# Pivot recurrence of the twisted factorisation in `vectors_and_diffusion`: the forward and backward chains interleaved on the Vector engine with a lagged completion wait

A Trainium2 kernel in raw Bass, reviewed for correctness before it was run.

## The reference

~~~python
import numpy as np
import jax
import jax.numpy as jnp
def _softmax(x, axis=-1):
    return jax.nn.softmax(x, axis=axis)
def _gelu(x):
    return jax.nn.gelu(x, approximate=True)
def _silu(x):
    return jax.nn.silu(x)
def _sigmoid(x):
    return jax.nn.sigmoid(x)
def _layernorm(x, axis=-1, eps=1e-05):
    m = jnp.mean(x, axis=axis, keepdims=True)
    v = jnp.var(x, axis=axis, keepdims=True)
    return (x - m) / jnp.sqrt(v + eps)
def _scatter_add(tgt, idx, src, axis=0):
    return tgt.at[idx].add(src)
def _segment_sum(src, seg, n):
    return jax.ops.segment_sum(src, seg, n)
kernel_name = 'mk_adj_resnorm_d4_adj_r2_e51247'
def setup_inputs(seed: int=0):
    np.random.seed(seed)
    _w = jnp.asarray
    def _rec_inputs():
        import jax
        import jax.numpy as jnp
        _gk = jax.random.key(seed)
        x = -0.000125 + 0.9999 * jax.random.normal(jax.random.fold_in(_gk, 1), (16, 512, 128), jnp.float32)
        _a = jax.random.bernoulli(jax.random.fold_in(_gk, 2), 0.03125, (512, 512))
        _a = jnp.logical_or(_a, jnp.swapaxes(_a, -1, -2))
        _a = jnp.logical_or(_a, jnp.eye(512, dtype=bool))
        _af = _a.astype(jnp.float32)
        _af = _af * jax.random.uniform(jax.random.fold_in(_gk, 3), (512, 512), jnp.float32, 0.05, 0.000488281)
        adj = _af
        return (x, adj)
    x, adj = _rec_inputs()
    def _L0_gnn_setup():
        import jax, jax.numpy as jnp
        import numpy as np
        B, T, D, H = (64, 1024, 128, 128)
        MAX_SKIP = 4
        def _lstm_last(Wih, Whh, bih, bhh, xs):
            N, _, Hd = xs.shape
            bias = bih + bhh
            def step(carry, x_t):
                h, c = carry
                g = x_t @ Wih.T + h @ Whh.T + bias
                i, f, gg, o = jnp.split(g, 4, axis=-1)
                c = jax.nn.sigmoid(f) * c + jax.nn.sigmoid(i) * jnp.tanh(gg)
                h = jax.nn.sigmoid(o) * jnp.tanh(c)
                return ((h, c), None)
            init = (jnp.zeros((N, Hd), xs.dtype), jnp.zeros((N, Hd), xs.dtype))
            (h_last, _), _ = jax.lax.scan(step, init, jnp.swapaxes(xs, 0, 1))
            return h_last
        key = jax.random.key(seed)
        ks = jax.random.split(key, 8)
        s = 0.05
        x = jax.random.normal(ks[0], (B, T, D), jnp.float32)
        adj = jax.random.uniform(ks[1], (T, T), jnp.float32) / T
        Wg0 = jax.random.normal(ks[2], (D, H), jnp.float32) * s
        bg0 = jnp.zeros((H,), jnp.float32)
        Wg1 = jax.random.normal(ks[3], (H, H), jnp.float32) * s
        bg1 = jnp.zeros((H,), jnp.float32)
        Wih = jax.random.normal(ks[4], (MAX_SKIP, 4 * H, H), jnp.float32) * s
        Whh = jax.random.normal(ks[5], (MAX_SKIP, 4 * H, H), jnp.float32) * s
        bih = jax.random.normal(ks[6], (MAX_SKIP, 4 * H), jnp.float32) * s
        bhh = jax.random.normal(ks[7], (MAX_SKIP, 4 * H), jnp.float32) * s
        return dict(x=x, adj=adj, Wg0=Wg0, bg0=bg0, Wg1=Wg1, bg1=bg1, Wih=Wih, Whh=Whh, bih=bih, bhh=bhh)
    _L0_gnn_all = _L0_gnn_setup()
    _L0_gnn_in = {k: v for k, v in _L0_gnn_all.items() if k in ('Wg0', 'bg0', 'Wg1', 'bg1', 'Wih', 'Whh', 'bih', 'bhh')}
    del _L0_gnn_all
    def _L1_gnn_setup():
        import jax, jax.numpy as jnp
        import numpy as np
        N_STEPS = 8
        SPATIAL_SCALE = 1.0
        key = jax.random.key(seed)
        ks = jax.random.split(key, 6)
        B, N, D = (32, 512, 128)
        x = jax.random.normal(ks[0], (B, N, D), dtype=jnp.float32)
        adj_mx = jax.random.uniform(ks[1], (N, N), dtype=jnp.float32) / N
        alpha_train = jnp.ones((N,), dtype=jnp.float32)
        w = jnp.eye(D, dtype=jnp.float32) + 0.01 * jax.random.normal(ks[2], (D, D), dtype=jnp.float32)
        d = jax.random.uniform(ks[3], (D,), dtype=jnp.float32)
        fc_in_w = jax.random.normal(ks[4], (D, D), dtype=jnp.float32) * (1.0 / np.sqrt(D))
        fc_in_b = jnp.zeros((D,), dtype=jnp.float32)
        return {'x': x, 'adj_mx': adj_mx, 'alpha_train': alpha_train, 'w': w, 'd': d, 'fc_in_w': fc_in_w, 'fc_in_b': fc_in_b, 'vt': 0}
    _L1_gnn_all = _L1_gnn_setup()
    _L1_gnn_in = {k: v for k, v in _L1_gnn_all.items() if k in ('alpha_train', 'w', 'd', 'fc_in_w', 'fc_in_b')}
    del _L1_gnn_all
    def _L2_gnn_setup():
        import jax, jax.numpy as jnp
        import numpy as np
        B, N, D_IN, HID, D_OUT = (64, 512, 128, 128, 128)
        key = jax.random.key(seed)
        kf, ka, kw1, kw2 = jax.random.split(key, 4)
        features = jax.random.normal(kf, (B, N, D_IN), dtype=jnp.float32)
        A = jax.random.uniform(ka, (N, N), dtype=jnp.float32)
        A = 0.5 * (A + A.T)
        lim1 = float(np.sqrt(6.0 / (D_IN + HID)))
        lim2 = float(np.sqrt(6.0 / (HID + D_OUT)))
        W1 = jax.random.uniform(kw1, (D_IN, HID), minval=-lim1, maxval=lim1, dtype=jnp.float32)
        b1 = jnp.zeros((HID,), jnp.float32)
        W2 = jax.random.uniform(kw2, (HID, D_OUT), minval=-lim2, maxval=lim2, dtype=jnp.float32)
        b2 = jnp.zeros((D_OUT,), jnp.float32)
        return {'features': features, 'A': A, 'W1': W1, 'b1': b1, 'W2': W2, 'b2': b2}
    _L2_gnn_all = _L2_gnn_setup()
    _L2_gnn_in = {k: v for k, v in _L2_gnn_all.items() if k in ('W1', 'b1', 'W2', 'b2')}
    del _L2_gnn_all
    def _L3_gnn_setup():
        import jax, jax.numpy as jnp
        import numpy as np
        BT, N, D, HEADS, E = (512, 64, 128, 4, 256)
        LRELU_SLOPE = 0.2
        EPS = 1e-08
        key = jax.random.key(seed)
        ks = jax.random.split(key, 8)
        d = D
        return {'H': jax.random.normal(ks[0], (BT, N, d), jnp.float32), 'W_lin': jax.random.normal(ks[1], (d, d), jnp.float32) / np.sqrt(d).astype(np.float32), 'W_val': jax.random.normal(ks[2], (d, d), jnp.float32) / np.sqrt(d).astype(np.float32), 'a': jax.random.normal(ks[3], (HEADS, d // HEADS), jnp.float32), 'W_out': jax.random.normal(ks[4], (d, d), jnp.float32) / np.sqrt(d).astype(np.float32), 'A0': jax.random.uniform(ks[5], (N, N), jnp.float32), 'src': jax.random.randint(ks[6], (E,), 0, N, jnp.int32), 'dst': jax.random.randint(ks[7], (E,), 0, N, jnp.int32)}
    _L3_gnn_all = _L3_gnn_setup()
    _L3_gnn_in = {k: v for k, v in _L3_gnn_all.items() if k in ('W_lin', 'W_val', 'a', 'W_out', 'src', 'dst')}
    del _L3_gnn_all
    return {'x': x, 'adj': adj, 'L0_gnn_Wg0': _L0_gnn_in['Wg0'], 'L0_gnn_bg0': _L0_gnn_in['bg0'], 'L0_gnn_Wg1': _L0_gnn_in['Wg1'], 'L0_gnn_bg1': _L0_gnn_in['bg1'], 'L0_gnn_Wih': _L0_gnn_in['Wih'], 'L0_gnn_Whh': _L0_gnn_in['Whh'], 'L0_gnn_bih': _L0_gnn_in['bih'], 'L0_gnn_bhh': _L0_gnn_in['bhh'], 'L1_gnn_alpha_train': _L1_gnn_in['alpha_train'], 'L1_gnn_w': _L1_gnn_in['w'], 'L1_gnn_d': _L1_gnn_in['d'], 'L1_gnn_fc_in_w': _L1_gnn_in['fc_in_w'], 'L1_gnn_fc_in_b': _L1_gnn_in['fc_in_b'], 'L2_gnn_W1': _L2_gnn_in['W1'], 'L2_gnn_b1': _L2_gnn_in['b1'], 'L2_gnn_W2': _L2_gnn_in['W2'], 'L2_gnn_b2': _L2_gnn_in['b2'], 'L3_gnn_W_lin': _L3_gnn_in['W_lin'], 'L3_gnn_W_val': _L3_gnn_in['W_val'], 'L3_gnn_a': _L3_gnn_in['a'], 'L3_gnn_W_out': _L3_gnn_in['W_out'], 'L3_gnn_src': _L3_gnn_in['src'], 'L3_gnn_dst': _L3_gnn_in['dst']}
def reference(x, adj, L0_gnn_Wg0, L0_gnn_bg0, L0_gnn_Wg1, L0_gnn_bg1, L0_gnn_Wih, L0_gnn_Whh, L0_gnn_bih, L0_gnn_bhh, L1_gnn_alpha_train, L1_gnn_w, L1_gnn_d, L1_gnn_fc_in_w, L1_gnn_fc_in_b, L2_gnn_W1, L2_gnn_b1, L2_gnn_W2, L2_gnn_b2, L3_gnn_W_lin, L3_gnn_W_val, L3_gnn_a, L3_gnn_W_out, L3_gnn_src, L3_gnn_dst):
    import jax
    import jax.numpy as jnp
    def _L0_gnn_ref(x, adj, Wg0, bg0, Wg1, bg1, Wih, Whh, bih, bhh):
        import jax, jax.numpy as jnp
        import numpy as np
        B, T, D, H = (64, 1024, 128, 128)
        MAX_SKIP = 4
        def _lstm_last(Wih, Whh, bih, bhh, xs):
            N, _, Hd = xs.shape
            bias = bih + bhh
            def step(carry, x_t):
                h, c = carry
                g = x_t @ Wih.T + h @ Whh.T + bias
                i, f, gg, o = jnp.split(g, 4, axis=-1)
                c = jax.nn.sigmoid(f) * c + jax.nn.sigmoid(i) * jnp.tanh(gg)
                h = jax.nn.sigmoid(o) * jnp.tanh(c)
                return ((h, c), None)
            init = (jnp.zeros((N, Hd), xs.dtype), jnp.zeros((N, Hd), xs.dtype))
            (h_last, _), _ = jax.lax.scan(step, init, jnp.swapaxes(xs, 0, 1))
            return h_last
        h = jax.nn.relu(jnp.einsum('ts,bsh->bth', adj, x @ Wg0 + bg0))
        h = jax.nn.relu(jnp.einsum('ts,bsh->bth', adj, h @ Wg1 + bg1))
        Bv, Tv, Hd = h.shape
        for p in range(1, MAX_SKIP + 1):
            nw = Tv // p
            wins = h[:, :nw * p, :].reshape(Bv * nw, p, Hd)
            last = _lstm_last(Wih[p - 1], Whh[p - 1], bih[p - 1], bhh[p - 1], wins)
            idx = jnp.arange(nw) * p + (p - 1)
            h = h.at[:, idx, :].set(last.reshape(Bv, nw, Hd))
        return h
    def _L1_gnn_ref(x, adj_mx, alpha_train, w, d, fc_in_w, fc_in_b, vt):
        import jax, jax.numpy as jnp
        import numpy as np
        N_STEPS = 8
        SPATIAL_SCALE = 1.0
        x0 = jax.lax.stop_gradient(x)
        h = jnp.einsum('bnd,ed->bne', x, fc_in_w) + fc_in_b
        alph = jax.nn.sigmoid(alpha_train)[:, None]
        d_clamped = jnp.clip(d, 0.0, 1.0)
        w_eff = w * d_clamped @ w.T
        dt = jnp.float32(SPATIAL_SCALE / N_STEPS)
        def euler_step(h, _):
            ax = jnp.einsum('nm,bmd->bnd', adj_mx, h)
            f = alph * 0.5 * (ax - h) + h @ w_eff - h + x0
            return (h + dt * f, None)
        h, _ = jax.lax.scan(euler_step, h, None, length=N_STEPS)
        return h
    def _L2_gnn_ref(features, A, W1, b1, W2, b2):
        import jax, jax.numpy as jnp
        import numpy as np
        B, N, D_IN, HID, D_OUT = (64, 512, 128, 128, 128)
        deg = jnp.sum(A, axis=0) + jnp.sum(A, axis=1) - jnp.diagonal(A)
        d_inv_sqrt = jnp.where(deg > 0, jax.lax.rsqrt(deg), 0.0)
        L = jnp.diag(deg) - A
        L_norm = d_inv_sqrt[:, None] * L * d_inv_sqrt[None, :]
        _, U = jnp.linalg.eigh(L_norm)
        agg = jnp.einsum('mn,bnd->bmd', U.T, features)
        h = jax.nn.relu(agg @ W1 + b1)
        out = h @ W2 + b2
        return jnp.einsum('nm,bmd->bnd', U, out)
    def _L3_gnn_ref(H, W_lin, W_val, a, W_out, A0, src, dst):
        import jax, jax.numpy as jnp
        import numpy as np
        BT, N, D, HEADS, E = (512, 64, 128, 4, 256)
        LRELU_SLOPE = 0.2
        EPS = 1e-08
        bt, n, d = H.shape
        h, dh = a.shape
        Xq = (H @ W_lin.T).reshape(bt, n, h, dh)
        Xv = (H @ W_val.T).reshape(bt, n, h, dh)
        Qs = Xq[:, src]
        Kt = Xq[:, dst]
        e = jnp.einsum('behd,hd->beh', jax.nn.leaky_relu(Qs + Kt, LRELU_SLOPE), a)
        e = e + jnp.log(A0[src, dst] + EPS)[None, :, None]
        e_t = e.transpose(1, 0, 2)
        m = jax.ops.segment_max(e_t, src, num_segments=n)
        ex = jnp.exp(e_t - m[src])
        denom = jax.ops.segment_sum(ex, src, num_segments=n)
        attn = ex / denom[src]
        Vt = Xv[:, dst].transpose(1, 0, 2, 3)
        Y = jax.ops.segment_sum(attn[..., None] * Vt, src, num_segments=n)
        Y = Y.transpose(1, 0, 2, 3).reshape(bt, n, d)
        return Y @ W_out.T
    x = _layernorm(x + _L0_gnn_ref(x, adj, L0_gnn_Wg0, L0_gnn_bg0, L0_gnn_Wg1, L0_gnn_bg1, L0_gnn_Wih, L0_gnn_Whh, L0_gnn_bih, L0_gnn_bhh), axis=-1)
    x = _layernorm(x + _L1_gnn_ref(x, adj, L1_gnn_alpha_train, L1_gnn_w, L1_gnn_d, L1_gnn_fc_in_w, L1_gnn_fc_in_b, 0), axis=-1)
    x = _layernorm(x + _L2_gnn_ref(x, adj, L2_gnn_W1, L2_gnn_b1, L2_gnn_W2, L2_gnn_b2), axis=-1)
    x = _layernorm(x + _L3_gnn_ref(x, L3_gnn_W_lin, L3_gnn_W_val, L3_gnn_a, L3_gnn_W_out, adj, L3_gnn_src, L3_gnn_dst), axis=-1)
    return x
_drawn_inputs = setup_inputs
def setup_inputs(seed=0):
    import zlib
    import numpy as np
    out = dict(_drawn_inputs(seed))
    spreads = {'L0_gnn_bg0': (0.0, 0.8),
     'L0_gnn_bg1': (0.0, 0.8),
     'L1_gnn_alpha_train': (1.0, 0.6),
     'L1_gnn_fc_in_b': (0.0, 0.1),
     'L2_gnn_b1': (0.0, 0.1),
     'L2_gnn_b2': (0.0, 0.1)}
    factors = {'L0_gnn_Wg0': 8.0, 'L0_gnn_Wg1': 6.73, 'L0_gnn_Wih': 3.879, 'L0_gnn_Whh': 8.0}
    for name, (base, spread) in spreads.items():
        noise = np.random.default_rng([zlib.crc32(name.encode()), seed]).standard_normal(out[name].shape)
        drawn = base * np.exp(spread * noise) if base else spread * noise
        out[name] = jnp.asarray(drawn.astype(out[name].dtype))
    for name, factor in factors.items():
        out[name] = (out[name] * factor).astype(out[name].dtype)
    return out
~~~

## The kernel before

This version passed the check below.

Parts that the change does not touch are left out, as marked.

~~~python
from contextlib import ExitStack
import concourse.bass as bass
import numpy as np
from concourse import mybir
F32 = mybir.dt.float32
I32 = mybir.dt.int32
ALU = mybir.AluOpType
ACT = mybir.ActivationFunctionType
AX = mybir.AxisListType
ds = bass.ds
P = 128
N = 512
C = N // P
B = 16
D = 128
TINY = 1e-30
HOUSE = N - 2
class Link:
    def __init__(self, eng, sem, lag=0):
        self.eng, self.sem, self.lag, self.n = eng, sem, lag, 0
    def __call__(self, ins):
        self.n += 1
        ins.then_inc(self.sem, 1)
        if self.n > self.lag:
            self.eng.wait_ge(self.sem, self.n - self.lag)
    def start(self, ins):
        self.n += 1
        ins.then_inc(self.sem, 1)
    def wait(self, back=0):
        self.eng.wait_ge(self.sem, self.n - back)
    def flush(self):
        self.eng.wait_ge(self.sem, self.n)
    def now(self, ins):
        self.n += 1
        ins.then_inc(self.sem, 1)
        self.flush()
    def restart(self):
        self.eng.sem_clear(self.sem)
        self.n = 0
def magnitude(dve, out, x):
    return dve.scalar_tensor_tensor(out=out, in0=x, scalar=-1.0, in1=x, op0=ALU.mult, op1=ALU.max)
def take(eng, sem, n=1):
    eng.wait_ge(sem, n)
    eng.sem_inc(sem, -n)
def allocators(nc, ctx):
    def sb(name, shape, dt=F32):
        return ctx.enter_context(nc.sbuf_tensor(name, shape, dt))
    def ps(name, shape, dt=F32):
        return ctx.enter_context(nc.psum_tensor(name, shape, dt))
    def sem(name):
        return ctx.enter_context(nc.semaphore(name))
    return sb, ps, sem
def laplacian(nc, k, adj):
    with ExitStack() as ctx:
# ... lines 55 to 66 left out
        row_ready = sem("row_ready")
        dve_link = sem("lap_dve_link")
        pool_link = sem("lap_pool_link")
        block = ctx.enter_context(nc.Block())
# ... lines 71 to 74 left out
        def _(pool):
            link = Link(pool, pool_link)
            link(pool.memset(k.ones[:], 1.0))
            pool.affine_select(out=k.ident[:], in_=k.ones[:], compare_op=ALU.is_equal, fill=0.0, base=0,
# ... lines 79 to 103 left out
        def _(dve):
            link = Link(dve, dve_link)
            rows, cols, diag, good, deg, root, inv, tmp = (sums[:, i, :] for i in range(8))
            dve.wait_ge(adj_loaded, 16)
# ... lines 108 to 123 left out
            dve.wait_ge(root_ready, 1)
            link(dve.reciprocal(inv, root))
            link(dve.tensor_tensor(inv, inv, deg, ALU.mult))
            link(dve.tensor_tensor(root, root, inv, ALU.add))
            link(dve.tensor_scalar(root, root, 0.5, None, ALU.mult))
            link(dve.reciprocal(inv, root))
            link(dve.tensor_tensor(inv, inv, good, ALU.mult))
            for c in range(C):
# ... lines 132 to 139 left out
            for c in range(C):
                here = k.neg[:, c, c * P:(c + 1) * P]
                link(dve.scalar_tensor_tensor(out=here, in0=k.ident[:], scalar=tmp[:, c:c + 1], in1=here,
                                              op0=ALU.mult, op1=ALU.add))
NB = 32
def tridiagonal(nc, k):
    with ExitStack() as ctx:
        sb, ps, sem = allocators(nc, ctx)
        BF16 = mybir.dt.bfloat16
        PARTS = 3
        A = sb("A", [P, C, N])
# ... lines 151 to 202 left out
        change_ready = sem("change_ready")
        dve_link = sem("tri_dve_link")
        act_link = sem("tri_act_link")
        pool_link = sem("tri_pool_link")
        block = ctx.enter_context(nc.Block())
        sgn, q, nb, half, tau, tau2, hk, v1, tv1 = (sc[:, i:i + 1] for i in range(9))
        HALF = NB // 2
        def wv(c, h=NB):
            return vwv[:, c, 0:h, 1:3]
        def window(c, start):
            return vwv[:, c].rearrange("p j t -> p (j t)")[:, start:start + 4 * NB]
        def pairs(ap, h=NB):
            return ap[:, 0:2 * h].rearrange("p (j t) -> p j t", t=2)
        def steps_of(steps):
            return ((0, HALF, HALF), (HALF, steps - HALF, NB))
        def panels(eng, panel):
            for c0 in range(C):
# ... lines 220 to 223 left out
        def flat(ap):
            return ap.rearrange("p c o -> p (c o)")
        @block.gpsimd
        def _(pool):
            link = Link(pool, pool_link)
            link(pool.memset(below[:], 1.0))
            link(pool.affine_select(out=first[:], in_=below[:], compare_op=ALU.is_equal, fill=0.0, base=-1,
# ... lines 231 to 284 left out
        def _(act):
            link = Link(act, act_link)
            act.wait_ge(set_up, 5)
            act.nop().then_inc(v_kept, 1)
            def panel(c0, base, steps):
                v = xezv[:, 3, c0:C]
                with act.Fori(0, steps) as j:
                    row = base + j
                    take(act, sums_ready)
                    act.activation(root[:], square, ACT.Sqrt, bias=tiny[:]).then_inc(root_ready, 1)
                    take(act, tau_ready)
                    act.copy(vwv[:, c0:C, ds(j, 1), 0:3:2].rearrange("p c o t -> p c (o t)"),
                             v.unsqueeze(2).broadcast_to([P, C - c0, 2])).then_inc(v_spread, 1)
                    link(act.activation(k.off[:, ds(row, 1)], nb, ACT.Copy, scale=-1.0))
                    link(act.copy(k.tau[:, ds(row, 1)], tau))
                    link(act.copy(k.refl[:, c0:C, ds(row, 1)], v.unsqueeze(2)))
                    act.nop().then_inc(v_kept, 1)
                    link.restart()
                take(act, turned_ready)
                act.copy(wv_t[:, c0 * P:N], change[:, 1, c0 * P:N]).then_inc(sides_ready, 1)
            panels(act, panel)
        @block.vector
        def _(dve):
            link = Link(dve, dve_link)
            dve.wait_ge(set_up, 5)
            link(dve.tensor_scalar(A[:], k.neg[:], -1.0, None, ALU.mult))
            link(dve.memset(xezv[:], 0.0))
            link.restart()
            def panel(c0, base, steps):
                n = C - c0
# ... lines 315 to 317 left out
                a_parts = [parts[:, i, c0:C, o:N] for i in range(PARTS)]
                def scaled(out, h, row):
                    return dve.tensor_tensor(out[:, c0:C, 0:2 * h].rearrange("p c (j t) -> p c j t", t=2),
                                             vwv[:, c0:C, 0:h, 0:2],
                                             pairs(row, h).unsqueeze(1).broadcast_to([P, n, h, 2]), ALU.mult)
                link.start(dve.memset(vwv[:], 0.0))
                link.start(dve.tensor_copy(e, flat(first[:, c0:C, ds(base, 1)])))
                link.start(dve.tensor_tensor(x, flat(A[:, c0:C, ds(base, 1)]), flat(below[:, c0:C, ds(base, 1)]), ALU.mult))
                link(dve.tensor_copy(a_parts[0], a))
                dve.nop().then_inc(grown, 1)
# ... lines 328 to 331 left out
                dve.nop().then_inc(panel_clear, 1)
                link.restart()
                def step(j, h):
                    row = base + j
                    link.start(dve.tensor_tensor(xx[:, :, c0:C], xezv[:, 0:2, c0:C],
                                                 xezv[:, 0:1, c0:C].broadcast_to([P, 2, n]), ALU.mult))
# ... lines 338 to 347 left out
                    link.start(dve.tensor_scalar(sgn, alpha, 0.0, 0.5, ALU.is_ge, ALU.subtract))
                    link(dve.reciprocal(q, root[:]))
                    link.start(dve.tensor_scalar(q, q, square, root[:], ALU.mult, ALU.add))
                    take(dve, coef_ready)
# ... lines 352 to 364 left out
                    link.wait(1)
                    link.start(dve.reciprocal(tau, half))
                    link.wait(1)
                    link.start(dve.tensor_reduce(corr[:, c0:C], prod[:, c0:C, 0:2 * h], AX.X, ALU.add))
# ... lines 369 to 373 left out
                    link.wait(3)
                    link.start(dve.tensor_tensor(ae[:, c0:C], flat(A[:, c0:C, ds(row + 1, 1)]), corr[:, c0:C], ALU.subtract))
                    link.wait(2)
                    link.start(dve.scalar_tensor_tensor(out=z, in0=v, scalar=tv1, in1=e, op0=ALU.mult, op1=ALU.subtract))
# ... lines 378 to 386 left out
                    link.start(dve.scalar_tensor_tensor(out=tp[:, c0:C], in0=p[:, c0:C], scalar=tau,
                                                        in1=flat(below[:, c0:C, ds(row, 1)]), op0=ALU.mult, op1=ALU.mult))
                    link(dve.tensor_copy(e, flat(first[:, c0:C, ds(row + 1, 1)])))
                    link.start(dve.scalar_tensor_tensor(out=base_x[:, c0:C], in0=tp[:, c0:C], scalar=v1, in1=ae[:, c0:C],
                                                        op0=ALU.mult, op1=ALU.subtract))
                    link(dve.scalar_tensor_tensor(out=tau_v[:, c0:C], in0=v, scalar=tau,
                                                  in1=flat(below[:, c0:C, ds(row + 1, 1)]), op0=ALU.mult, op1=ALU.mult))
                    link.start(dve.tensor_tensor(base_x[:, c0:C], base_x[:, c0:C], flat(below[:, c0:C, ds(row + 1, 1)]),
                                                 ALU.mult))
                    take(dve, v_spread)
# ... lines 397 to 401 left out
                    link.wait(1)
                    dve.scalar_tensor_tensor(out=vwv[:, c0:C, ds(j, 1), 1:2].rearrange("p c o t -> p (c o t)"), in0=v,
                                             scalar=hk, in1=tp[:, c0:C], op0=ALU.mult, op1=ALU.add).then_inc(grown, 1)
                    link.wait()
                    dve.nop().then_inc(x_ready, 1)
                for start, count, h in steps_of(steps):
                    unroll = 4 if count % 4 == 0 else 2
                    with dve.Fori(0, count // unroll) as j:
                        for u in range(unroll):
                            step(j * unroll + (start + u), h)
                        link.restart()
                take(dve, x_ready)
                take(dve, turned_ready)
                dve.tensor_copy(vw_t[:, o:N], change[:, 0, o:N]).then_inc(sides_ready, 1)
                take(dve, change_ready)
                link(dve.tensor_tensor(a, a, change[:, c0:C, o:N], ALU.subtract))
                link.restart()
            panels(dve, panel)
            for c in range(C):
# ... lines 421 to 426 left out
ROUNDS = 4
CUTS = 15
BLOCK = 8
SPLITS = (N // 32, N // 16, N // 8, N // 4, N // 2)
def eigenvalues(nc, k):
    L = C * CUTS
    H = N // 2
    BF16 = mybir.dt.bfloat16
    EXPONENT, TOP = 0x7F800000, 0x7F000000
    with ExitStack() as ctx:
# ... lines 437 to 473 left out
        set_up = sem("eig_set_up")
        dve_link = sem("eig_dve_link")
        block = ctx.enter_context(nc.Block())
        flat = cut[:].rearrange("p g j -> p (g j)")
# ... lines 478 to 497 left out
        def _(pe):
            pe.nop().then_inc(sign_free, 2)
            pe.wait_ge(set_up, 2)
            def sweep():
                take(pe, total_clear)
                pe.matmul(total[:], identb[:], zero[:], start=True, stop=True, skip_group_check=True)
                with pe.Fori(0, H // BLOCK // 2) as _:
                    for b in range(2):
                        take(pe, sign_full)
                        for way in range(2):
                            last = pe.matmul(total[:], identb[:], sign[:, b, way].rearrange("p s l -> p (s l)"),
                                             start=False, stop=True, skip_group_check=True)
                        last.then_inc(sign_free, 1)
# ... lines 511 to 521 left out
        def _(dve):
            link = Link(dve, dve_link)
            dve.memset(zero[:], 0.0).then_inc(set_up, 1)
            dve.tensor_copy(identb[:], k.ident[:]).then_inc(set_up, 1)
            link(dve.tensor_copy(rows[:, 0, :], k.diag[:, 0:H]))
            link(dve.tensor_copy(rows[:, 1, :], k.diag[:, H:N][:, ::-1]))
            link(dve.memset(off2[:], 0.0))
            for way, src in ((0, k.off[:, 0:H - 1]), (1, k.off[:, H:N - 1][:, ::-1])):
                link(dve.scalar_tensor_tensor(out=off2[:, way, 1:H], in0=src, scalar=-1.0, in1=src,
                                              op0=ALU.mult, op1=ALU.mult))
            link(magnitude(dve, span[:], k.diag[:]))
# ... lines 533 to 548 left out
            take(dve, poly_free)
            link.restart()
            pair = Link(dve, dve_link, lag=1)
            def sweep():
                link(dve.memset(poly[:, 0, :, 0, :], 0.0))
                link(dve.memset(poly[:, 0, :, 1, :], 1.0))
                link.restart()
                with dve.Fori(0, H // BLOCK // 2) as i:
                    for b in range(2):
                        for s in range(BLOCK):
                            row = i * (2 * BLOCK) + (b * BLOCK + s)
                            last = s == BLOCK - 1
                            for way in range(2):
                                pair(dve.scalar_tensor_tensor(out=term[:, way, :], in0=flat, scalar=rows[:, way, ds(row, 1)],
                                                              in1=poly[:, b, way, s + 1, :], op0=ALU.subtract, op1=ALU.mult))
                            if last:
                                pair(dve.tensor_scalar(size2[:], poly[:, b, :, s:s + 2, :].bitcast(I32), EXPONENT, None,
                                                       ALU.bitwise_and))
                            for way in range(2):
                                pair(dve.scalar_tensor_tensor(out=poly[:, b, way, s + 2, :], in0=poly[:, b, way, s, :],
                                                              scalar=off2[:, way, ds(row, 1)], in1=term[:, way, :],
                                                              op0=ALU.mult, op1=ALU.subtract))
                                if last and way == 0:
                                    pair(dve.tensor_tensor(size[:], size2[:, :, 0, :], size2[:, :, 1, :], ALU.max))
                                elif last:
                                    pair(dve.tensor_scalar(size[:], size[:], -1.0, float(TOP), ALU.mult, ALU.add))
                        pair.flush()
                        dve.nop().then_inc(poly_full, 1)
                        newest = poly[:, b, :, BLOCK:BLOCK + 2, :]
                        take(dve, poly_free)
                        pair.now(dve.tensor_tensor(poly[:, 1 - b, :, 0:2, :], newest,
                                                   size[:].bitcast(F32).unsqueeze(2).broadcast_to([P, 2, 2, L]), ALU.mult))
                    pair.restart()
                p0, p1, r0, r1 = (poly[:, 0, way, s, :] for way in range(2) for s in range(2))
                e = k.off[:, H - 1:H]
                m = [meet[:, j, :] for j in range(4)]
# ... lines 585 to 598 left out
            sweep()
            link.restart()
            for l in range(L):
                pair(dve.scalar_tensor_tensor(out=passed[:, l % 2, :], in0=need_row[:], scalar=count[:, l:l + 1],
                                              in1=passed[:, l % 2, :], op0=ALU.is_le, op1=ALU.add))
            pair.flush()
            dve.nop().then_inc(passed_ready, 1)
            take(dve, all_passed_ready)
            pair.now(dve.scalar_tensor_tensor(out=k.lam[:], in0=all_passed[:], scalar=width[:], in1=k.lam[:],
                                              op0=ALU.mult, op1=ALU.add))
            pair.restart()
            with dve.Fori(0, ROUNDS) as _:
                link(dve.tensor_scalar(width[:], width[:], 1.0 / (CUTS + 1), None, ALU.mult))
                link(dve.tensor_scalar(steps[:], k.iota[:, 1:CUTS + 1], width[:], None, ALU.mult))
                link(dve.tensor_tensor(cut[:], steps[:].unsqueeze(1).broadcast_to([P, C, CUTS]),
                                       k.lam[:].unsqueeze(2).broadcast_to([P, C, CUTS]), ALU.add))
                link.restart()
                sweep()
                link(dve.tensor_tensor(fewer[:], count[:].rearrange("p (g j) -> p g j", g=C),
                                       need[:].unsqueeze(2).broadcast_to([P, C, CUTS]), ALU.is_ge))
                link(dve.tensor_reduce(moved[:], fewer[:], AX.X, ALU.add))
                link(dve.scalar_tensor_tensor(out=k.lam[:], in0=moved[:], scalar=width[:], in1=k.lam[:],
                                              op0=ALU.mult, op1=ALU.add))
                link.restart()
            link(dve.tensor_scalar(width[:], width[:], 0.5, None, ALU.mult))
            link(dve.tensor_scalar(k.lam[:], k.lam[:], width[:], None, ALU.add))
STEPS = 8
def diffusion_terms(nc, k):
    dt = 1.0 / STEPS
    from math import comb
    with ExitStack() as ctx:
# ... lines 630 to 633 left out
        W = sb("W", [P, D])
# ... lines 635 to 640 left out
        pe_done = sem("df_pe")
        dve_link = sem("df_dve")
        block = ctx.enter_context(nc.Block())
        ready = [0]
        @block.vector
        def _(dve):
            link = Link(dve, dve_link)
            dve.wait_ge(sig, 1)
            link(dve.tensor_scalar(half[:], half[:], 0.5 * dt, None, ALU.mult))
            link(dve.tensor_tensor(S[:], k.adj_t[:], half[:].unsqueeze(1).broadcast_to([P, C, N]), ALU.mult))
            link(dve.tensor_scalar(keep[:], half[:], -1.0, 1.0 - dt, ALU.mult, ALU.add))
            for c in range(C):
                here = slice(c * P, (c + 1) * P)
                link(dve.tensor_tensor(keep[:, here], keep[:, here], k.ident[:], ALU.mult))
                link(dve.tensor_tensor(S[:, c, here], S[:, c, here], keep[:, here], ALU.add))
            link(dve.tensor_scalar(dcol[:], k.cols[:, 34:35], 0.0, 1.0, ALU.max, ALU.min))
            link(dve.tensor_scalar(scaled[:], k.sq_t[:, 0, :], dcol[:], dt, ALU.mult, ALU.mult))
# ... lines 658 to 684 left out
        def _(pe):
            pe.wait_ge(dve_link, ready[1])
            pe.matmul(bank[:, 0, 0:D], k.sq_t[:, 0, :], scaled[:], start=True, stop=True).then_inc(pe_done, 1)
            for j in range(2, STEPS + 1):
                pe.wait_ge(dve_link, ready[j])
                pe.matmul(bank[:, j % 2, 0:D], W[:], power[:, j - 1, :], start=True, stop=True).then_inc(pe_done, 1)
            pe.wait_ge(dve_link, ready[STEPS + 2])
            for i in range(STEPS + 1):
                pe.matmul(bank[:, 2 + i // 4, (i % 4) * D:(i % 4 + 1) * D], k.w[:, 4, :], pi[:, i, :], start=True, stop=True)
# ... lines 694 to 696 left out
def vectors_and_diffusion(nc, k):
    with ExitStack() as ctx:
# ... lines 699 to 702 left out
        free = sem("horner_free")
        piv = sb("piv", [P, N, 2, C])
        sq = sb("sq", [P, N, 2])
        rec = sb("rec", [P, 2, C])
        gam, mask = k.adj, k.u
        low = sb("low", [P, C])
# ... lines 709 to 715 left out
        tops_ready = sem("tops_ready")
        dve_link = sem("vec_dve_link")
        block = ctx.enter_context(nc.Block())
        @block.gpsimd
# ... lines 720 to 723 left out
        def _(pe):
            def rows_of(half, j):
                return half * 2 + j // C, j % C
            def step(half, i, src):
                for j in range(8):
                    g, nt = rows_of(half, j)
                    if nt == 0:
                        take(pe, free, C)
                    here = bank[:, j, :]
                    pe.matmul(here.rearrange("p (b d) -> p b d", d=D), k.ones[0:1, :],
                              k.r[:, ds(i, 1), :].broadcast_to([1, 4, D]), start=True, stop=False)
                    for b in range(4):
                        last = pe.matmul(here[:, b * D:(b + 1) * D], k.h[:, g * 4 + b, nt * P:(nt + 1) * P],
                                         k.M[:, ds(i, 1), :].rearrange("p i d -> p (i d)"),
                                         start=False, stop=(src is None and b == 3))
                    if src is not None:
                        for c in range(C):
                            last = pe.matmul(here, k.S[:, c, nt * P:(nt + 1) * P],
                                             acc[:, src, c, j // C * 4:j // C * 4 + 4, :].rearrange("p b d -> p (b d)"),
                                             start=False, stop=(c == C - 1))
                    last.then_inc(full, 1)
            for half in range(2):
                step(half, STEPS, None)
                step(half, STEPS - 1, 0)
                with pe.Fori(0, (STEPS - 2) // 2) as n:
                    step(half, n * -2 + (STEPS - 2), 1)
                    step(half, n * -2 + (STEPS - 3), 0)
                step(half, 0, 1)
        @block.scalar
        def _(act):
            def evacuate(half, to):
                for j in range(8):
                    g, nt = half * 2 + j // C, j % C
                    take(act, full)
                    there = k.x[:, nt, g * 4:g * 4 + 4, :] if to is None else acc[:, to, nt, j // C * 4:j // C * 4 + 4, :]
                    act.copy(there, bank[:, j, :].rearrange("p (b d) -> p b d", d=D)).then_inc(free, 1)
            act.nop().then_inc(free, 2 * C)
            for half in range(2):
                evacuate(half, 0)
                evacuate(half, 1)
                with act.Fori(0, (STEPS - 2) // 2 - half) as _:
                    evacuate(half, 0)
                    evacuate(half, 1)
                if half:
                    evacuate(half, 0)
                    act.wait_ge(norm_ready, 1)
                    act.activation(root[:], norm[:], ACT.Sqrt).then_inc(root_ready, 1)
                    evacuate(half, 1)
                evacuate(half, None)
        @block.vector
        def _(dve):
            link = Link(dve, dve_link)
            link(dve.tensor_tensor(k.work[:, 0:N], k.off[:], k.off[:], ALU.mult))
            link(dve.tensor_scalar(k.work[:, 0:N], k.work[:, 0:N], 1e-36, -1.0, ALU.max, ALU.mult))
            link(dve.memset(sq[:], 0.0))
            link(dve.tensor_copy(sq[:, 1:N, 0], k.work[:, 0:N - 1]))
            link(dve.tensor_copy(sq[:, 1:N, 1], k.work[:, 0:N - 1][:, ::-1]))
            lam_all = k.lam[:].unsqueeze(1).broadcast_to([P, N, C])
            link(dve.tensor_tensor(piv[:, :, 0, :], k.diag[:].unsqueeze(2).broadcast_to([P, N, C]), lam_all, ALU.subtract))
            link(dve.tensor_tensor(piv[:, :, 1, :], k.diag[:, ::-1].unsqueeze(2).broadcast_to([P, N, C]), lam_all,
                                   ALU.subtract))
            link.restart()
            per = 7
            with dve.Fori(0, (N - 1) // per) as i:
                for j in range(per):
                    row = i * per + (j + 1)
                    link(dve.reciprocal(rec[:].rearrange("p t g -> p (t g)"),
                                        piv[:, ds(i * per + j, 1), :, :].rearrange("p o t g -> p (o t g)")))
                    for way in range(2):
                        here = piv[:, ds(row, 1), way, :].rearrange("p o g -> p (o g)")
                        dve.scalar_tensor_tensor(out=here, in0=rec[:, way, :], scalar=sq[:, ds(row, 1), way],
                                                 in1=here, op0=ALU.mult, op1=ALU.add).then_inc(dve_link, 1)
                        link.n += 1
                    link.flush()
                link.restart()
            top = piv[:, :, 0, :].rearrange("p k g -> p g k")
            bottom = piv[:, ::-1, 1, :].rearrange("p k g -> p g k")
            diag = k.diag[:].unsqueeze(1).broadcast_to([P, C, N])
            offs = k.off[:].unsqueeze(1).broadcast_to([P, C, N])
            link(dve.tensor_tensor(gam[:], top, bottom, ALU.add))
            link(dve.tensor_tensor(gam[:], gam[:], diag, ALU.subtract))
            for g in range(C):
                link(dve.tensor_scalar(gam[:, g, :], gam[:, g, :], k.lam[:, g:g + 1], None, ALU.add))
            link(magnitude(dve, gam[:], gam[:]))
            link(dve.tensor_reduce(low[:], gam[:], AX.X, ALU.min))
            for g in range(C):
                link(dve.tensor_scalar(mask[:, g, :], gam[:, g, :], low[:, g:g + 1], None, ALU.is_le))
            both = piv[:].rearrange("p k t g -> p (k t g)")
            link(dve.tensor_scalar(gam[:].rearrange("p g k -> p (g k)"), both[:, 0:C * N], 0.0, TINY, ALU.is_equal, ALU.mult))
            link(dve.tensor_tensor(both[:, 0:C * N], both[:, 0:C * N], gam[:].rearrange("p g k -> p (g k)"), ALU.add))
            link(dve.tensor_scalar(gam[:].rearrange("p g k -> p (g k)"), both[:, C * N:], 0.0, TINY, ALU.is_equal, ALU.mult))
            link(dve.tensor_tensor(both[:, C * N:], both[:, C * N:], gam[:].rearrange("p g k -> p (g k)"), ALU.add))
            link(dve.reciprocal(both, both))
            up, down = top, bottom
            link(dve.scalar_tensor_tensor(out=up, in0=top, scalar=-1.0, in1=offs, op0=ALU.mult, op1=ALU.mult))
            link(dve.memset(down[:, :, 0:1], 0.0))
            link(dve.scalar_tensor_tensor(out=down[:, :, 1:N], in0=bottom[:, :, 1:N], scalar=-1.0,
                                          in1=k.off[:, 0:N - 1].unsqueeze(1).broadcast_to([P, C, N - 1]),
                                          op0=ALU.mult, op1=ALU.mult))
            for g in range(C):
                link(dve.tensor_tensor_scan(gam[:, g, ::-1], up[:, g, ::-1], mask[:, g, ::-1], 0.0, ALU.mult, ALU.add))
                link(dve.tensor_tensor_scan(k.vec[:, g, :], down[:, g, :], mask[:, g, :], 0.0, ALU.mult, ALU.add))
            link(dve.tensor_tensor(k.vec[:], k.vec[:], gam[:], ALU.add))
            link(dve.tensor_tensor(k.vec[:], k.vec[:], mask[:], ALU.subtract))
            link(dve.tensor_tensor(gam[:], k.vec[:], k.vec[:], ALU.mult))
            dve.tensor_reduce(norm[:], gam[:], AX.X, ALU.add).then_inc(norm_ready, 1)
            dve.tensor_copy(one[:, 0:1], k.lam[:, C - 1:C]).then_inc(top_ready, 1)
            dve.wait_ge(root_ready, 1)
            link(dve.reciprocal(norm[:], root[:]))
            dve.wait_ge(tops_ready, 1)
            tol, se, ae = one[:, 2:3], one[:, 3:4], one[:, 4:5]
            link(dve.tensor_scalar(tol, one[:, 1:2], 1.0, 8.0 * 2.0 ** -24, ALU.add, ALU.mult))
            a, b, c, d, big, want, sign, c128, c384, t1, t2 = (s[:, j, :] for j in range(11))
            def join(m, c):
                link(dve.tensor_scalar(se, k.off[:, m - 1:m], 0.0, 2.0, ALU.is_ge, ALU.mult))
                link(dve.tensor_scalar(se, se, -1.0, None, ALU.add))
                link(dve.tensor_tensor(ae, se, k.off[:, m - 1:m], ALU.mult))
                link(dve.tensor_tensor(a, k.vec[:, :, m - 1], norm[:], ALU.mult))
                link(dve.tensor_tensor(b, k.vec[:, :, m], norm[:], ALU.mult))
                link(dve.tensor_scalar(b, b, se, None, ALU.mult))
# ... lines 844 to 882 left out
def back_transform(nc, k):
    LEVELS = 7
    with ExitStack() as ctx:
# ... lines 886 to 897 left out
        consts = sem("bt_consts")
        dve_link = sem("bt_dve_link")
        block = ctx.enter_context(nc.Block())
        @block.gpsimd
# ... lines 902 to 950 left out
        def _(dve):
# ... lines 952 to 955 left out
            def done():
                dve.drain().then_inc(dve_done, 1)
            chain = Link(dve, dve_link)
            for c in range(C):
                chain(dve.tensor_tensor(junk[:, c, :], k.tau[:, c * P:(c + 1) * P], k.ident[:], ALU.mult))
# ... lines 961 to 1157 left out
def lstms(nc, k):
    with ExitStack() as ctx:
# ... lines 1160 to 1171 left out
        state_ready = [sem(f"state_ready{i}") for i in range(2)]
        dve_link = sem("lstm_dve_link")
        block = ctx.enter_context(nc.Block())
        plan = [(s, max(1, min(s, 4) if s != 3 else 2), N // s) for s in range(1, 5)]
        FUNCS = (ACT.Sigmoid, ACT.Sigmoid, ACT.Tanh, ACT.Sigmoid)
        def windows(s, nb, nw, i, slot, t):
            return k.h[:, ds(i * (2 * nb) + slot * nb, nb), t:t + s * (nw - 1) + 1:s]
        @block.tensor
        def _(pe):
# ... lines 1181 to 1226 left out
        def _(dve):
            link = Link(dve, dve_link)
            for slot in range(2):
                dve.nop().then_inc(state_ready[slot], 1)
            for s, nb, nw in plan:
                n = nb * nw
                with dve.Fori(0, B // nb // 2) as i:
                    for t in range(s):
# ... lines 1235 to 1244 left out
                        for slot in range(2):
# ... lines 1246 to 1249 left out
                            else:
                                split = "p (b w) -> p b w"
                                dve.tensor_tensor(windows(s, nb, nw, i, slot, t), og.rearrange(split, w=nw),
                                                  th.rearrange(split, w=nw), ALU.mult).then_inc(state_ready[slot], 1)
                    link.restart()
def add_turned(nc, k):
    with ExitStack() as ctx:
# ... lines 1257 to 1276 left out
def layer_norm(nc, k, tag, out=None):
    R = C * B
    with ExitStack() as ctx:
# ... lines 1280 to 1282 left out
        root = sb("root" + tag, [P, R])
        sq = sb("sq" + tag, [P, C, B, D])
        centred = sem("centred" + tag)
        squared = sem("squared" + tag)
        var_ready = sem("var_ready" + tag)
        root_ready = sem("root_ready" + tag)
        stored = sem("stored" + tag)
        dve_link = sem("ln_dve" + tag)
        block = ctx.enter_context(nc.Block())
        @block.scalar
        def _(act):
            for c in range(C):
                act.wait_ge(centred, c + 1)
                act.activation(sq[:, c], k.x[:, c], ACT.Square).then_inc(squared, 1)
            act.wait_ge(var_ready, 1)
            act.activation(root[:], var[:], ACT.Sqrt).then_inc(root_ready, 1)
        @block.vector
        def _(dve):
            link = Link(dve, dve_link)
            per = lambda t, c: t[:, c * B:(c + 1) * B]
            for c in range(C):
                link(dve.tensor_reduce(per(mean, c), k.x[:, c], AX.X, ALU.add))
                link(dve.tensor_scalar(per(mean, c), per(mean, c), 1.0 / D, None, ALU.mult))
                dve.tensor_tensor(k.x[:, c], k.x[:, c], per(mean, c).unsqueeze(2).broadcast_to([P, B, D]),
                                  ALU.subtract).then_inc(centred, 1)
            for c in range(C):
                dve.wait_ge(squared, c + 1)
                link(dve.tensor_reduce(per(var, c), sq[:, c], AX.X, ALU.add))
            dve.tensor_scalar(var[:], var[:], 1.0 / D, 1e-5, ALU.mult, ALU.add).then_inc(var_ready, 1)
            dve.wait_ge(root_ready, 1)
            link(dve.reciprocal(root[:], root[:]))
            for c in range(C):
                link(dve.tensor_tensor(k.x[:, c], k.x[:, c], per(root, c).unsqueeze(2).broadcast_to([P, B, D]),
                                       ALU.mult))
        @block.sync
        def _(sp):
            if out is not None:
                for c in range(C):
                    sp.wait_ge(dve_link, 3 * C + 2 + c)
                    sp.dma_start(out[:, c * P:(c + 1) * P, :].rearrange("b p d -> p b d"), k.x[:, c]).then_inc(stored, 16)
                sp.wait_ge(stored, 16 * C)
# ... lines 1324 to 1429 left out
E = 256
HEADS = 4
EC = E // P
def attention(nc, k):
    DH = D // HEADS
    with ExitStack() as ctx:
# ... lines 1436 to 1448 left out
        a_wide = sb("a_wide", [P, HEADS, P])
        pair = sb("pair", [P, 2, 2, E])
        gath = sb("gath", [P, B, E])
        lrelu = sb("lrelu", [P, B, E])
# ... lines 1453 to 1464 left out
        added = sem("at_added")
        dve_link = sem("at_link")
        pool_done = sem("at_pool")
        block = ctx.enter_context(nc.Block())
# ... lines 1469 to 1568 left out
        def _(dve):
            link = Link(dve, dve_link)
            turn = [0]
            def theirs():
# ... lines 1573 to 1588 left out
            for h in range(HEADS):
                here = slice(h * DH, (h + 1) * DH)
                link(dve.tensor_copy(a_cols[here, h:h + 1], k.cols[here, 35:36]))
            for h in range(HEADS):
                link(dve.tensor_scalar(a_wide[:, h, :], k.ones[:], a_cols[:, h:h + 1], None, ALU.mult))
# ... lines 1594 to 1614 left out
            for b in range(0, B, 2):
                theirs()
                flat = lrelu[:, b:b + 2, :].rearrange("p b e -> p (b e)")
                two = pair[:, 0, :, :].rearrange("p b e -> p (b e)")
                link(dve.tensor_copy(two, area[:, b // 2 % 2, :]))
                link(dve.scalar_tensor_tensor(out=flat, in0=two, scalar=0.2, in1=two, op0=ALU.mult, op1=ALU.max))
# ... lines 1621 to 1627 left out
            for b in range(0, B, 2):
                for h in range(HEADS):
                    theirs()
                    for half_ in range(2):
                        for f in range(EC):
                            link(dve.tensor_tensor(pair[:, half_, f, :], area[:, 6 + n % 2, half_ * E:(half_ + 1) * E],
                                                   mask[:, f, :], ALU.add))
                    for half_ in range(2):
# ... lines 1636 to 1727 left out
def kernel(**inputs):
# ... lines 1729 to 1734 left out
    for name in inputs:
        a = _np.ascontiguousarray(inputs[name])
        arrays[name + "_dram"] = a
        ins[name] = nc.dram_tensor(name + "_dram", a.shape, _mybir.dt.from_np(a.dtype), kind="ExternalInput").ap()
    out = nc.dram_tensor("out_dram", (16, 512, 128), _mybir.dt.float32, kind="ExternalOutput").ap()
# ... lines 1740 to 1743 left out
~~~

## The change

The loop advances two independent pivot recurrences, one from each end of the tridiagonal matrix, for 511 rows. The joint reciprocal is split into one per direction, so the order becomes reciprocal 0, reciprocal 1, update 0, update 1. Each instruction then depends on the one two places earlier. `Link(dve, dve_link, lag=1)` waits only for that older instruction, so one direction's latency hides behind the other's work.

~~~diff
--- before.py
+++ after.py
@@ -783,20 +783,20 @@
             link(dve.tensor_tensor(piv[:, :, 1, :], k.diag[:, ::-1].unsqueeze(2).broadcast_to([P, N, C]), lam_all,
                                    ALU.subtract))
             link.restart()
             per = 7
+            pair = Link(dve, dve_link, lag=1)
             with dve.Fori(0, (N - 1) // per) as i:
                 for j in range(per):
-                    row = i * per + (j + 1)
-                    link(dve.reciprocal(rec[:].rearrange("p t g -> p (t g)"),
-                                        piv[:, ds(i * per + j, 1), :, :].rearrange("p o t g -> p (o t g)")))
+                    def pivots(way, shift):
+                        return piv[:, ds(i * per + (j + shift), 1), way, :].rearrange("p o g -> p (o g)")
                     for way in range(2):
-                        here = piv[:, ds(row, 1), way, :].rearrange("p o g -> p (o g)")
-                        dve.scalar_tensor_tensor(out=here, in0=rec[:, way, :], scalar=sq[:, ds(row, 1), way],
-                                                 in1=here, op0=ALU.mult, op1=ALU.add).then_inc(dve_link, 1)
-                        link.n += 1
-                    link.flush()
-                link.restart()
+                        pair(dve.reciprocal(rec[:, way, :], pivots(way, 0)))
+                    for way in range(2):
+                        pair(dve.scalar_tensor_tensor(out=pivots(way, 1), in0=rec[:, way, :],
+                                                      scalar=sq[:, ds(i * per + (j + 1), 1), way], in1=pivots(way, 1),
+                                                      op0=ALU.mult, op1=ALU.add))
+                pair.restart()
             top = piv[:, :, 0, :].rearrange("p k g -> p g k")
             bottom = piv[:, ::-1, 1, :].rearrange("p k g -> p g k")
             diag = k.diag[:].unsqueeze(1).broadcast_to([P, C, N])
             offs = k.off[:].unsqueeze(1).broadcast_to([P, C, N])
~~~

## The check

The check is the build for the chip, then a run in the instruction-level simulator with its race detector on. The run must end, and the outputs must be finite and agree with the reference within bounds. The ways it can end:

A. it passes
B. a data race: two accesses to the same memory (SBUF, PSUM or DRAM) that nothing orders, a PSUM bank conflict among them
C. a semaphore race: a wait that different increments can meet, or an increment or clear that is not ordered with a wait and can change what the wait sees
D. deadlock or hang: instructions wait on each other for ever, whether the build finds the cycle, the simulator stops, or the run times out
E. NaN or inf turns up in an output or on the way
F. wrong values: finite, but they differ from the reference by more than the check allows
G. a read of memory that was never written or still holds another tile's data, or an access out of bounds
H. the build refuses the kernel: no space, an operand or instruction that the hardware rules do not allow, or a check of the builder such as low-precision accumulation
I. the chip stops the program with an error

## The review, before the run

**Least trust: the end of each trip, `pair.restart()`.** `Link.restart` is `self.eng.sem_clear(self.sem)` followed by `self.n = 0`, with no wait of its own.

A trip issues 7 × 4 = 28 counted Vector instructions. With `lag=1`, call k issues its instruction and then waits for `k - 1`. The last call, `update(1)` of `j = 6`, is number 28 and waits for 27. The clear comes next, and nothing has waited for increment 28.

The removed code issued 21 instructions and ended every row with `link.flush()`, so its clear always found the count complete. The other lagged loop in the file, in `eigenvalues`, ends with `pair.now(...)`, which flushes before `pair.restart()`. The new loop has no counterpart.

The clear and the waits run on the sequencer, while the increment fires when the Vector instruction completes. The Trainium skill's PSUM page says that a sequencer-only instruction waits for earlier work to be dispatched, not completed. Increment 28 can therefore land on either side of the clear.

If it lands after, the next trip starts at 1. Its first wait, `wait_ge(dve_link, 1)` after reciprocal 1, is meant for reciprocal 0 but can be met by the old update. Every later wait in that trip can then pass one instruction early. This recurs at all 73 trip ends.

**Data over the same edge.** In a new trip call 1 does not wait, since `n > lag` is false. Reciprocal 0 needs old instruction 27, which was waited for. Reciprocal 1 needs old instruction 28: it reads the `piv` row that instruction wrote and overwrites the `rec[:, 1, :]` it read. No semaphore orders the two.

The skill's VectorE page states that the pipeline drain does not make a same-engine read after write safe. After the last trip, `gam = top + bottom` reads the last backward pivot under the same gap. The following `link(...)`, with `link.n` at 0, may also take the stray increment as its own.

The unsafe clear comes earlier in program order than these accesses, so a semaphore report is likelier first than a data-race report.

**Inside a trip, safe.**
- Update 0 (call 3) needs reciprocal 0 (call 1); the wait after call 2 is for 1.
- Update 1 (call 4) needs reciprocal 1 (call 2); the wait after call 3 is for 2.
- The next row's reciprocal 0 (call 5) needs update 0 (call 3), both for the pivot row and for reuse of `rec[:, 0, :]`; the wait after call 4 is for 3.
- Two increments in flight from one in-order engine under a lagged wait is the pattern `eigenvalues` already uses.

**Entry to the loop, safe.** The two `piv` initialisers, the `sq` copies and the memset each go through `link(...)` with lag 0, and `link.restart()` follows a complete wait. The first trip starts from a true zero.

**Indices and shapes, safe.**
- 511 = 73 × 7, and the row read plus one reaches at most 511.
- `piv[:, ds(..., 1), way, :]` rearranged to `[P, C]` matches `rec[:, way, :]`, and the scalar `sq[:, ds(..., 1), way]` is `[P, 1]` as before.
- The `pivots` closure is called in the same iteration that defines it, so `j` is the intended one.

**Other engines, safe.** The change touches no PSUM, no DMA and no cross-engine semaphore. In the visible code only the Vector engine waits on this section's `dve_link`.

**Numerics, safe.** The reciprocals, operands and operation order per direction are unchanged, so the arithmetic is the same if ordering holds.

**Hang, unlikely.** A late increment leaves the count too high, so it only loosens waits. An early one leaves the exact count.

Chances: A 7%, B 21%, C 68%, D 1%, E 0.5%, F 1%, G 0.5%, H 0.5%, I 0.5%.

Forecast: C.

## The result

The version failed with a semaphore race.

~~~text
SemaphoreRace: DVE (I-9877) clears semaphore 191:vec_dve_link from 28 to 0 but is not ordered after these increments of it, which may then land after it:
  DVE (I-9869) (incremented it to 28)
~~~

## The repair

A later version passed the same check. Against the failing version:

~~~diff
--- before.py
+++ after.py
@@ -547,22 +547,23 @@
             link(dve.tensor_scalar(flat, number[:], width[:], bound[:], ALU.mult, ALU.add))
             dve.nop().then_inc(total_clear, 1)
             take(dve, poly_free)
             link.restart()
             pair = Link(dve, dve_link, lag=1)
             def sweep():
                 link(dve.memset(poly[:, 0, :, 0, :], 0.0))
                 link(dve.memset(poly[:, 0, :, 1, :], 1.0))
                 link.restart()
-                with dve.Fori(0, H // BLOCK // 2) as i:
-                    for b in range(2):
+                with dve.Fori(0, H // BLOCK // 4) as i:
+                    for turn in range(4):
+                        b = turn % 2
                         for s in range(BLOCK):
-                            row = i * (2 * BLOCK) + (b * BLOCK + s)
+                            row = i * (4 * BLOCK) + (turn * BLOCK + s)
                             last = s == BLOCK - 1
                             for way in range(2):
                                 pair(dve.scalar_tensor_tensor(out=term[:, way, :], in0=flat, scalar=rows[:, way, ds(row, 1)],
                                                               in1=poly[:, b, way, s + 1, :], op0=ALU.subtract, op1=ALU.mult))
                             if last:
                                 pair(dve.tensor_scalar(size2[:], poly[:, b, :, s:s + 2, :].bitcast(I32), EXPONENT, None,
                                                        ALU.bitwise_and))
                             for way in range(2):
                                 pair(dve.scalar_tensor_tensor(out=poly[:, b, way, s + 2, :], in0=poly[:, b, way, s, :],
@@ -789,18 +790,19 @@
                 for j in range(per):
                     def pivots(way, shift):
                         return piv[:, ds(i * per + (j + shift), 1), way, :].rearrange("p o g -> p (o g)")
                     for way in range(2):
                         pair(dve.reciprocal(rec[:, way, :], pivots(way, 0)))
                     for way in range(2):
                         pair(dve.scalar_tensor_tensor(out=pivots(way, 1), in0=rec[:, way, :],
                                                       scalar=sq[:, ds(i * per + (j + 1), 1), way], in1=pivots(way, 1),
                                                       op0=ALU.mult, op1=ALU.add))
+                pair.flush()
                 pair.restart()
             top = piv[:, :, 0, :].rearrange("p k g -> p g k")
             bottom = piv[:, ::-1, 1, :].rearrange("p k g -> p g k")
             diag = k.diag[:].unsqueeze(1).broadcast_to([P, C, N])
             offs = k.off[:].unsqueeze(1).broadcast_to([P, C, N])
             link(dve.tensor_tensor(gam[:], top, bottom, ALU.add))
             link(dve.tensor_tensor(gam[:], gam[:], diag, ALU.subtract))
             for g in range(C):
                 link(dve.tensor_scalar(gam[:, g, :], gam[:, g, :], k.lam[:, g:g + 1], None, ALU.add))
~~~

## Which parts matter

Each of these was run through the same check:

- only the part of the repair at lines 556 to 559 (from `with dve.Fori(0, H // BLOCK // 2) as i:`) of the failing version: failed with a semaphore race, as before
- only the part of the repair at lines 798 to 798 (from `pair.restart()`) of the failing version: passed the check

## Why

The fault is at the end of each trip of the pivot loop, where `pair.restart()` follows the last `pair(...)` call directly. `restart` is `self.eng.sem_clear(self.sem)` and `self.n = 0`; it does not wait.

`pair = Link(dve, dve_link, lag=1)` issues an instruction, counts it, and then waits for `self.n - self.lag`. Each row makes four calls, two reciprocals and two updates. A trip has `per = 7` rows, so it makes 4 × 7 = 28 calls.

The last of these is the update for `way` 1 in row `j = 6`. It raises the semaphore to 28, but the wait behind it is only for 27. The clear comes next, so 27 increments are ordered before it and one is not.

The tool's message has the same arithmetic: `clears semaphore 191:vec_dve_link from 28 to 0`, with the single unordered increment `(incremented it to 28)`. The number 28 fits the last call of a trip. The message does not say which of the 73 trips it was.

If that increment landed after the clear, the semaphore would hold 1 where the code assumes 0. In the next trip, `wait_ge(dve_link, 1)` after the second reciprocal could be met by the old update, and later waits could each pass one instruction early.

After the last trip, `link` starts again with `link.n` at 0. Its first wait, behind `link(dve.tensor_tensor(gam[:], top, bottom, ALU.add))`, could be met in the same way.

The version before issued 3 × 7 = 21 counted instructions per trip and called `link.flush()` in every row, so its clear always met a finished count. The lagged loop in `eigenvalues` ends with `pair.now(...)`, which flushes, before its own `pair.restart()`.

The line of the repair that matters is `pair.flush()` before `pair.restart()`. It waits for `self.n`, which is 28 there, so every increment is ordered before the clear. The run with only that part passed.

This is a cure and does not merely silence the check. The same wait orders the last update before the next trip's second reciprocal, which reads that pivot row and rewrites `rec[:, 1, :]`. It also orders that update before the `gam` addition after the loop. It costs one full wait per trip and keeps the lagged overlap inside the trip.

The other part changes the `sweep` loop in `eigenvalues` to four blocks per trip: 8 trips of 32 rows where there were 16 of 16, still 256 rows. It has nothing to do with the fault. The run with only that part failed with a semaphore race, as before.

The evidence does not settle whether the failing version would also have been reported for a data race, because the run reported only the semaphore race. It also does not show wrong values: the reported clear went from 28, so the increment had been counted by then.

## On a chip

It could do harm, though no chip run is shown: the Trainium skill's PSUM page says that the sequencer waits only for dispatch of earlier instructions, so the clear can pass the last update and leave a stray count. The clearest danger is after the loop, where `link` could then run one wait short through directly dependent `gam` instructions. The skill's VectorE page reports stale same-engine reads between consecutive instructions with no semaphore, but also that one intervening instruction removed them in its tests, so the harm between trips is less certain.

## The review in hindsight

The forecast was right, and for the right cause. The deciding step was counting a trip with its lag: the last call "is number 28 and waits for 27. The clear comes next, and nothing has waited for increment 28." The tool then named that one increment. The comparison with `pair.now(...)` in `eigenvalues` showed which line was missing. The one report was a semaphore race, as the review thought likelier; no data-race report is shown.

One point needs a limit. For the edge between trips the review leaned on the VectorE page's warning about same-engine reads, but reciprocal 0 of the new trip stands between the old update 1 and reciprocal 1. The same page says that one intervening instruction removed the stale read in its tests. The missing order is still a fault, but the stronger case for stale data is the `gam` addition after the last trip, and the `link` chain behind it, which the review mentioned only briefly.

## What to carry to other kernels

When a wait after every instruction becomes a lagged wait, the last `lag` increments can still be open at the end of the loop body. Before any clear or reset of that counter, look for a full wait on the final count, and work out the number: here 28 issued against 27 waited for. A helper named `restart` should be read for whether it waits, since a clear that was safe under full waits can become a race without being edited. The same full wait also carries the data order into the next trip and into the code after the loop.
